# A change to a kernel

A Trainium2 kernel in raw Bass for eight cores. Each change is traced through the code before it is run; then its result is given, and at the end why.

## The inputs

The reference program's inputs, by name, type and shape, before any split over the cores:

~~~text
x: float32 [32, 64, 256]
ctx_512: float32 [32, 64, 64]
L0_attn_q_w: float32 [256, 256]
L0_attn_q_b: float32 [256]
L0_attn_k_w: float32 [256, 256]
L0_attn_k_b: float32 [256]
L0_attn_v_w: float32 [256, 256]
L0_attn_v_b: float32 [256]
L0_attn_o_w: float32 [256, 256]
L0_attn_o_b: float32 [256]
L0_xattn_q_norm_w: float32 [256]
L0_xattn_k_norm_w: float32 [64]
L0_xattn_w_out: float32 [256, 256]
L0_ffn_Wq: float32 [256, 256]
L0_ffn_Wk: float32 [256, 256]
L0_ffn_Wv: float32 [256, 256]
L0_ffn_Wo: float32 [256, 256]
L0_ffn_w_ln1: float32 [256]
L0_ffn_w_ln2: float32 [256]
L0_ffn_Wr: float32 [8, 256]
L0_ffn_Wg: float32 [8, 512, 256]
L0_ffn_Wu: float32 [8, 512, 256]
L0_ffn_Wd: float32 [8, 256, 512]
L1_attn_w_qkv: float32 [384, 256]
L1_attn_b_qkv: float32 [384]
L1_attn_w_out: float32 [256, 256]
L1_attn_b_out: float32 [256]
L1_xattn_Wq: float32 [2048, 256]
L1_xattn_w_kc_q: float32 [16, 128, 192]
L1_xattn_w_kc_kv: float32 [16, 128, 64]
L1_xattn_W_qr: float32 [16, 192, 64]
L1_xattn_W_kr: float32 [16, 64, 64]
L1_xattn_Wo: float32 [256, 2048]
L1_ffn_weight_up: float32 [1024, 256]
L1_ffn_weight_down: float32 [256, 1024]
L1_ffn_norm_weight: float32 [256]
L1_ffn_gamma: float32 [256]
~~~

## The kernel

This version passes the check below. Parts that the changes do not touch are left out, as marked.

~~~python
# ... lines 1 to 5 stand in the diff
ALU = mybir.AluOpType
ACT = mybir.ActivationFunctionType
AX = mybir.AxisListType
F32 = mybir.dt.float32
BF16 = mybir.dt.bfloat16
F32R = mybir.dt.float32r
U32 = mybir.dt.uint32
CORES = 8
B, S, D = 32 // CORES, 64, 256
DC = 64
P = 128
PAIRS = B // 2
TOK = B * S
KC = D // P
E, I = 8, 512
# ... lines 21 to 28 left out
def pieces(widths):
    at, out = 0, {}
# ... lines 31 to 38 left out
EARLY = [("l0_q", 512), ("l0_kv", 1024), ("l0_o", 512), ("x_o", 512),
# ... lines 40 to 50 left out
def shape_tables():
# ... lines 52 to 68 left out
    fold = [(0, 0), (1, 0), (1, 1), (2, 1)]
# ... lines 70 to 78 left out
    def __init__(self, sem, base=0):
        self.sem, self.base = sem, base
def pipelined(eng, groups, per, stages):
    deepest = max(lag for _, lag in stages)
    for unit in range(groups * per + deepest):
# ... lines 84 to 86 left out
def wait_done(eng, sem, unit, times=1):
    eng.wait_ge(sem.sem, sem.base + (unit + 1) * times)
def wait_freed(eng, sem, unit, back, times=1):
    if isinstance(unit, int) and unit < back:
        return
    eng.wait_ge(sem.sem, sem.base + (unit + 1 - back) * times)
def least(value, limit):
    return min(value, limit) if isinstance(value, int) else value
def decoder(nc, dram, out):
    with ExitStack() as ctx:
        def sbuf(name, shape, dt=F32):
            return ctx.enter_context(nc.sbuf_tensor(name, shape, dt))
        def signals_of(prefix, names):
            return {n: Signal(ctx.enter_context(nc.semaphore(f"{prefix}_{n}"))) for n in names.split()}
        def sems(prefix, names):
            return named(**signals_of(prefix, names))
        def part(tensor, widths, at=0):
# ... lines 104 to 108 left out
        XT = sbuf("XT", [P, KC, TOK])
        ctx_tok = sbuf("ctx_tok", [P, PAIRS, DC])
        with nc.sbuf_tensor("big_r", [P, 16384], F32R) as big_r, nc.sbuf_tensor("mid_r", [P, 12288], F32R) as mid_r:
# ... lines 112 to 120 left out
        ones = sbuf("ones", [P, P])
# ... lines 122 to 125 left out
        ps = ctx.enter_context(nc.psum_tensor("ps", [P, 8, 512], F32))
        T, SM = part(tables, TABLES), part(small, SMALL)
        early = part(big, EARLY)
        l1a_all = sbuf("l1a_w", [P, A_O + 2 * D])
        l1a_w = part(l1a_all, L1A[:3] + [("a_o", 2 * D)])
        x_parts = big_r[:, 11008:11008 + 2 * KC * TOK].rearrange("p (n k t) -> p n k t", n=2, k=KC)
# ... lines 132 to 139 left out
        vbd = wk.vbd.rearrange("p (b n) -> p b n", b=2)
# ... lines 141 to 145 left out
        xe = wk.xe.rearrange("p (b k t) -> p b k t", b=2, k=KC)
        head_out = sbuf("head_out", [P, 2, D])
        ld = sems("ld", "x0 xt0 early0 ctx tables causal small early l1a latent_q latent_kq latent_o latent_s ffn expert0 expert1")
        setup = sems("setup", "ones causal ident")
        stored = sems("out", "y")
        POST = "y stats aggr eps rstd xn x_stored ss ms rr xo xtr xe xt_stored"
        def stat_cols(slot, j, n=1):
            return stat[:, slot * 64 + j:slot * 64 + j + n]
        def dve_add_residual(L, i, slot, unit, pair, acc, out_ready, acc_times=1):
# ... lines 155 to 181 left out
        def dve_norm_rms(L, unit, slot, to):
            wait_done(nc.vector, L.s.rstd, unit)
            nc.vector.tensor_scalar(to, xn[:, slot].rearrange("p (a c) -> p a c", a=2), stat_cols(slot, 8), stat_cols(slot, 25),
                                    ALU.subtract, ALU.mult).then_inc(L.s.xo.sem, 1)
        def pool_store_x(L, unit, slot, pair):
            wait_done(nc.gpsimd, L.s.y, unit)
            nc.gpsimd.tensor_tensor(X[:, pair, :], X[:, pair, :], xn[:, slot], ALU.add).then_inc(L.s.x_stored.sem, 1)
# ... lines 189 to 196 left out
        def pool_rms(L, unit, slot):
            wait_done(nc.gpsimd, L.s.ms, unit)
            nc.gpsimd.tensor_tensor(stat_cols(slot, 14), stat_cols(slot, 13), T.negsq, ALU.pow).then_inc(L.s.rr.sem, 1)
# ... lines 200 to 245 stand in the diff
                wait_done(eng, L.s.xo, PAIRS - 1)
        lin = named(kind="lin", bias_x=True, norm=True, rms=1e-5, transposes=False, router=False, xt_scale=None, twice=False, next_eps=1e-5,
                              s=sems("lin", POST + " q_psum kv_psum qb kb vb low ex qk kvz kvz_masked att "
# ... lines 249 to 255 left out
        def lin_pool():
# ... lines 257 to 259 left out
            clear_values_pool(cross)
# ... lines 261 to 275 left out
        def lin_pe():
# ... lines 277 to 280 left out
            def project(i, k):
# ... lines 282 to 317 left out
            def turn(i, k):
# ... lines 319 to 325 left out
            def project_out(i, k):
# ... lines 327 to 360 left out
        def lin_dve():
# ... lines 362 to 383 left out
            def keep_heads(i, k):
# ... lines 385 to 388 left out
                for b in range(2):
                    ins = dve.tensor_tensor(kvz[:, k, 2 * b:2 * b + 2, :], ps[:, 4 + b, 0:272].rearrange("p (h n) -> p h n", h=2),
                                            mask, ALU.mult)
                ins.then_inc(s.kvz_masked.sem, 1)
            def divide(i, k):
# ... lines 394 to 403 left out
                for h in range(2):
                    rec = lin_rec[:, k, 8 * h:8 * h + 8, None].broadcast_to([P, 8, 16])
                    ins = dve.tensor_tensor(an[:, k, h * P:(h + 1) * P].rearrange("p (n e) -> p n e", n=8),
# ... lines 407 to 441 left out
        QUANT = "xw amax gam inv_gam q1 q2 part down own_y"
        def only(names):
            return " ".join(n for n in counted if n not in names.split())
        cross = soft("cross", QUANT + " xn ss ms rr summed k xt_stored x_high qk_psum v_psum xb avT1 routed lg", scale=0.25, rms=1e-5, next_eps=1e-5, xt_scale=SM.ln1, masked=True, v_ahead=None)
        causal_self = soft("self0", QUANT + " summed k y rope qk_t xq kst xb avT1 stats aggr eps rstd xn", scale=0.25, norm=False, rms=1e-5,
                           xt_scale=SM.ln2, router=True, masked=True, twice=True)
# ... lines 448 to 458 left out
        x_high = sbuf("x_high", [P, KC, TOK], F32R)
# ... lines 460 to 464 left out
        logits = sbuf("logits", [P, PAIRS, E])
# ... lines 466 to 473 left out
        TURNED = {"cross": (6, D), "self0": (6, D), "self1": (2, P)}
# ... lines 475 to 490 left out
        def at(L, i, k):
            return 2 * L.upp * i + k, k % 2, 2 * i + k // L.upp, k // L.upp, k % L.upp
# ... lines 493 to 514 left out
        def cross_values_act():
# ... lines 516 to 518 left out
            for p in range(PAIRS):
                for b in range(2):
                    for x in range(2):
                        dst = head_values(cross, p)[64 * x:64 * x + 64, b, :, 16 * x:16 * x + 16]
                        src = ctx_tok[64 * b:64 * b + 64, p, :].rearrange("p (g x d) -> p g x d", g=2, x=2)[:, :, x, :]
                        ins = act.activation(dst, src, ACT.Copy)
# ... lines 525 to 538 left out
        def latent_values_act():
# ... lines 540 to 542 left out
            for p in range(PAIRS):
                for b in range(2):
                    for x in range(2):
                        ins = act.activation(vbd[64 * x:64 * x + 64, p, b * P + 64 * x:b * P + 64 * x + 64],
                                             ctx_tok[64 * b:64 * b + 64, p, :], ACT.Copy)
                ins.then_inc(s.vbd.sem, 1)
        def keep_warm(bank, n):
            for _ in range(n):
                nc.tensor.matmul(ps[:, bank, :], ident_bf[:, :], causal[:, :], start=True, stop=True)
        def soft_pe(L):
            s, pe = L.s, nc.tensor
            def project(i, k):
# ... lines 555 to 592 left out
            def scores(i, k):
# ... lines 594 to 625 left out
            def turn(i, k):
# ... lines 627 to 656 left out
            def values(i, k):
# ... lines 658 to 674 left out
            def turn_heads(i, k):
# ... lines 676 to 682 left out
                bank, wide = TURNED[L.kind]
# ... lines 684 to 686 left out
            def project_out(i, k):
# ... lines 688 to 690 left out
                if L.kind == "latent":
                    if p:
                        wait_freed(pe, s.y, p, 1)
                        keep_warm(7, 6)
# ... lines 695 to 700 left out
                pairs = {"cross": [(avT[:, us, a], early.x_o, a) for a in range(2)],
                         "self0": [(avT[:, us, a], early.f_o, a) for a in range(2)],
                         "self1": [(avT[:, a, 0], l1a_w.a_o, a) for a in range(2)],
                         "latent": [(c_parts[:, a, n], None, (b, n)) for n in range(8) for a, b in PRODUCTS]}[L.kind]
                for n, (lhs, w, at0) in enumerate(pairs):
                    rhs = o_parts[:, at0[0], at0[1]] if w is None else w[:, at0 * D:(at0 + 1) * D]
                    mm = pe.matmul(ps[:, 7, 0:D], lhs, rhs, start=n == 0, stop=n == len(pairs) - 1)
# ... lines 708 to 729 stand in the diff
            s, act = L.s, nc.scalar
            def copy_xt(i, k):
                u, us, p, slot, a = at(L, i, k)
                if a == L.upp - 1:
                    act_copy_xt(L, p, slot)
            def copy_qkv(i, k):
                u, us, p, slot, a = at(L, i, k)
                if a:
                    return
                wait_done(act, s.qk_t if L.kind == "cross" else s.qk_psum, p)
                wait_freed(act, s.scored, p, 2, L.upp)
                if L.kind in ("cross", "self0"):
                    act.activation(qT[:, slot], ps[:, q_bank(L, p), 0:256].rearrange("p (a t) -> p a t", a=2),
                                   ACT.Copy).then_inc(s.q.sem, 1)
                else:
                    for m in range(2):
                        ins = act.activation(qT[:, slot, m], ps[:, 6, m * P:(m + 1) * P], ACT.Identity, bias=SM.l1_qb[:, m:m + 1])
                    ins.then_inc(s.q.sem, 1)
                    wait_freed(act, s.kbd, p, 2)
                    act.activation(kT[:, slot, 0], ps[:, 6, 256:384], ACT.Identity, bias=SM.l1_kb).then_inc(s.k.sem, 1)
            def spread_v(i, k):
# ... lines 751 to 757 left out
                for b in range(2):
                    rb = slice(64 * b, 64 * b + 64)
                    for x in range(2):
                        rx = slice(64 * x, 64 * x + 64)
                        dst = head_values(L, slot)[rx, b, :, 16 * x:16 * x + 16].rearrange("p (c a g) d -> p c a g d", c=2, a=2)
                        src = ps[rb, 5, 256:512].rearrange("p (a c g x d) -> p a c g x d", a=2, c=2, g=2, x=2)
                        for c in range(2):
                            ins = act.activation(dst[:, c], src[:, :, c, :, x, :], ACT.Copy)
# ... lines 766 to 770 left out
            def square(i, k):
                u, us, p, slot, a = at(L, i, k)
                act_square(L, p, slot)
            def copy_pt(i, k):
# ... lines 775 to 777 left out
                act.activation(pT[:, 0:4], ps[:, 2, :].rearrange("p (n t) -> p n t", n=4), ACT.Copy).then_inc(s.ptc0.sem, 1)
                if L.kind in ("self1", "latent"):
                    wait_done(act, s.pt1, u)
                    act.activation(pT[:, 4:8], ps[:, 3, :].rearrange("p (n t) -> p n t", n=4), ACT.Copy).then_inc(s.ptc1.sem, 1)
            def copy_av(i, k):
                u, us, p, slot, a = at(L, i, k)
                if L.kind == "latent":
                    wait_freed(act, s.o, p, 1)
                    act.wait_ge(s.av.sem, s.av.base + 2 * u + 1)
                    act.activation(c_parts[:, 0, 0:4], ps[:, 4, :].rearrange("p (n t) -> p n t", n=4), ACT.Copy).then_inc(s.avT.sem, 1)
                    wait_done(act, s.av, u, 2)
                    act.activation(c_parts[:, 0, 4:8], ps[:, 6, :].rearrange("p (n t) -> p n t", n=4), ACT.Copy).then_inc(s.avT1.sem, 1)
                    return
                wait_done(act, s.avt, u)
                if L.upp == 2:
                    wait_freed(act, s.o, p, 1)
                else:
# ... lines 795 to 817 stand in the diff
        def soft_dve(L):
            s, dve = L.s, nc.vector
            def bank(u):
                return score_banks(L, u).rearrange("p c (n t) -> p c n t", t=64)
            def top(i, k):
                u, us, p, slot, a = at(L, i, k)
                wait_done(dve, s.scored, u)
                dve.tensor_reduce(scores_max[:, us].rearrange("p (c n) -> p c n", c=2), bank(u), AX.X, ALU.max).then_inc(s.maxed.sem, 1)
            def below_top(i, k):
                u, us, p, slot, a = at(L, i, k)
                wait_done(dve, s.maxed, u)
                wait_freed(dve, s.pt1, u, 2)
                dve.tensor_tensor(sd[:, us].rearrange("p (c n t) -> p c n t", c=2, t=64), bank(u),
                                  scores_max[:, us].rearrange("p (c n) -> p c n", c=2)[:, :, :, None].broadcast_to([P, 2, 8, 64]), ALU.subtract).then_inc(s.subbed.sem, 1)
            def inverse_sum(i, k):
                u, us, p, slot, a = at(L, i, k)
# ... lines 834 to 842 left out
            def divide_heads(i, k):
# ... lines 844 to 851 left out
                dst = head_out[:, us, 0:16 * d].rearrange("p (m x d) -> p m x d", x=2, d=d)
                dve.tensor_tensor(dst, out_heads[:, :, 0:2 * d].rearrange("p m (x d) -> p m x d", x=2),
                                  inv[:, :, :, None].broadcast_to([P, 8, 2, d]), ALU.mult).then_inc(s.normed.sem, 1)
            def rotate_q(i, k):
# ... lines 856 to 868 left out
                for m in range(2):
                    ins = dve.tensor_tensor(xq[:, slot, m * P:(m + 1) * P].rearrange("p (c g d) -> p c g d", c=2, g=4),
                                            by_tile(xr)[:, m], by_tile(part2)[:, m], ALU.add)
                ins.then_inc(s.xq.sem, 1)
            def spread_k(i, k):
# ... lines 874 to 876 left out
                for m in range(2):
                    dst = kbd[:, slot, m * 512:(m + 1) * 512].rearrange("p (b g t) -> p b g t", b=2, g=4)
                    keys = ps[:, k_bank(L, p), 256 + m * P:256 + (m + 1) * P].rearrange("p (b t) -> p b t", b=2)[:, :, None, :]
                    ins = dve.tensor_tensor(dst, keys.broadcast_to([P, 2, 4, 64]), mask, ALU.mult)
# ... lines 881 to 886 left out
            def spread_v(i, k):
# ... lines 888 to 893 left out
                for b in range(2):
                    rb = slice(64 * b, 64 * b + 64)
                    for x in range(2):
                        rx = slice(64 * x, 64 * x + 64)
                        dst = head_values(L, slot)[rx, b, :, 8 * x:8 * x + 8]
                        src = ps[rb, 7, 256:320].rearrange("p (g x d) -> p g x d", g=4, x=2)[:, :, x, :]
                        bias = SM.l1_vb[rb].rearrange("p (g x d) -> p g x d", g=4, x=2)[:, :, x, :]
                        ins = dve.tensor_tensor(dst, src, bias, ALU.add)
                ins.then_inc(s.vbd.sem, 1)
            def post(step):
                def stage(i, k):
                    u, us, p, slot, a = at(L, i, k)
                    if a == L.upp - 1:
                        step(p, slot)
                return stage
# ... lines 909 to 914 left out
            def low_part(i, k):
                u, us, p, slot, a = at(L, i, k)
                for half, (copied, bank) in enumerate(((s.avT, 4), (s.avT1, 6))):
                    wait_done(dve, copied, u)
                    dve.tensor_tensor(c_parts[:, 1, 4 * half:4 * half + 4], ps[:, bank, :].rearrange("p (n t) -> p n t", n=4),
                                      c_parts[:, 0, 4 * half:4 * half + 4].bitcast(F32), ALU.subtract).then_inc(c_low.sem, 1)
# ... lines 921 to 925 left out
            stages += [(rotate_q, 0)] if L.kind == "cross" else [(spread_k, g.project)] if L.kind == "self0" else []
            if not L.norm:
                stages += [(post(lambda p, slot: dve_scale_rms(L, p, slot)), g.out + 2),
                           (post(lambda p, slot: dve_mean_square(L, p, slot)), g.out + 1)]
            stages += [(top, g.scores), (below_top, g.scores)]
            stages += ([(copy_pt, g.turn)] if L.kind in ("cross", "self0") else []) + (fold_stage(fold_dve, 0) if L.kind == "self1" else [])
            stages += [(post(add), g.out), (inverse_sum, g.scores)] if L.kind == "latent" else [(divide_heads, g.turn), (post(add), g.out)]
            if L.kind == "cross":
                stages += [(post(lambda p, slot: dve_norm_rms(L, p, slot, two(xo[:, slot], D))), g.out)]
            if L.kind in ("cross", "self1"):
                stages += [(post(lambda p, slot: dve_norm(L, p, slot)), g.out)]
            if L.kind == "latent":
# ... lines 938 to 943 stand in the diff
        def soft_pool(L):
# ... lines 945 to 950 stand in the diff
                    return
                if L.bias_x:
                    pool.tensor_tensor(X[:, p, :], X[:, p, :], SM.l1_ob, ALU.add).then_inc(s.xb.sem, 1)
            def spread_k(i, k):
                u, us, p, slot, a = at(L, i, k)
# ... lines 956 to 960 left out
                for m in range(2 if L.kind == "self0" else 1):
                    n = 2 * heads * 64
                    dst = kbd[:, slot, m * n:(m + 1) * n].rearrange("p (b g t) -> p b g t", b=2, g=heads)
                    keys = kT[:, slot, m].rearrange("p (b t) -> p b t", b=2)[:, :, None, :].broadcast_to([P, 2, heads, 64])
                    ins = pool.tensor_tensor(dst, keys, mask[:, None, :, None].broadcast_to([P, 2, heads, 64]), ALU.mult)
                ins.then_inc(s.kbd.sem, 1)
            def post(step):
                def stage(i, k):
                    u, us, p, slot, a = at(L, i, k)
                    if a == L.upp - 1:
                        step(p, slot)
                return stage
            g = L.lags
            stages = [(load, g.scores)] if L.bias_x else []
            if not L.norm:
                stages += [(post(lambda p, slot: pool_rms(L, p, slot)), g.out + 1)]
            if L.norm:
                stages += [(post(lambda p, slot: pool_rstd(L, p, slot)), g.out)]
# ... lines 979 to 986 stand in the diff
        def cross_keys_dve():
            s, dve = prep.s, nc.vector
            sq, kw, part2 = k_tmp[:, 0], k_tmp[:, 1], k_tmp[:, 2]
# ... lines 990 to 993 left out
            def step(ins):
                n[0] += 1
                ins.then_inc(s.dve_keys.sem, 1)
# ... lines 997 to 1002 left out
            step(dve.tensor_tensor(kw, ctx_tok[:, :, :], r[:, :, None].broadcast_to([P, PAIRS, DC]), ALU.mult))
# ... lines 1004 to 1015 left out
            for x in range(2):
                dve.tensor_tensor(h(rope_w[:, 1])[:, :, x], h(SM.x_qnw)[:, :, 1 - x],
                                  T.sin16[:, None, 8 * x:8 * x + 8].broadcast_to([P, 16, 8]), ALU.mult).then_inc(s.rope_w.sem, 1)
        def cross_keys_pool():
            nc.gpsimd.wait_ge(prep.s.key_ms.sem, prep.s.key_ms.base + 1)
            nc.gpsimd.tensor_tensor(scores_sum[:, 1, 0:PAIRS], scores_sum[:, 0, 0:PAIRS], T.negsq.broadcast_to([P, PAIRS]), ALU.pow).then_inc(prep.s.key_rms.sem, 1)
        prep = named(s=sems("prep", "dve_keys key_ms key_rms keys rope_w"))
        moe = sems("moe", "top idx gap ex one p1 p2 idxf hot hot1 hot2 cw cwe gu silu h h_high h_low w_high w_low w_low_pool down acc")
        WE = sum(w for _, w in EXPERT)
        best = sbuf("best", [P, PAIRS, 8])
        best_at = sbuf("best_at", [P, PAIRS, 8], U32)
        best_f = sbuf("best_f", [P, PAIRS, 8])
        hot = sbuf("hot", [P, 2, PAIRS, E])
        share = sbuf("share", [P, 4, PAIRS])
        cw = sbuf("cw", [P, E, PAIRS])
        cwe = sbuf("cwe", [P, 2, PAIRS])
        raw = [big[:, 4864 + n * WE:4864 + (n + 1) * WE] for n in range(2)]
        w_parts = [mid_r[:, (1 - n) * 2 * WE:(2 - n) * 2 * WE].rearrange("p (n w) -> p n w", n=2) for n in range(2)]
        expert = [[part(w_parts[n][:, x], EXPERT) for x in range(2)] for n in range(2)]
        hidden = big_r[:, 0:16 * GT].rearrange("p (b n m t) -> p b n m t", b=2, n=2, m=4)
        PRODUCTS = ((0, 0), (0, 1), (1, 0))
# ... lines 1037 to 1058 stand in the diff
            for n in range(2):
                dve.tensor_tensor(hot[:, n], iota, best_f[:, :, n:n + 1].broadcast_to([P, PAIRS, E]),
                                  ALU.is_equal).then_inc(moe.hot.sem, 1)
            for n in range(2):
                dve.wait_ge(moe.hot.sem, n + 1)
                dve.tensor_tensor(hot[:, n], hot[:, n], share[:, 2 + n, :, None].broadcast_to([P, PAIRS, E]),
# ... lines 1065 to 1073 stand in the diff
            pe = nc.tensor
            def gate_up(i, k):
                u, us, e, slot, c = moe_place(i, k)
                if c == 0:
                    pe.wait_ge(moe.w_low.sem, e + 2)
                    if e:
                        pe.wait_ge(moe.w_low_pool.sem, 2 * e)
                for m in range(MT):
                    j = MT * u + m
                    wait_freed(pe, moe.h, j, 2)
                    for n, name in enumerate(("gate", "up")):
                        for y, (a, b) in enumerate(PRODUCTS):
                            w = (expert[slot][a].gate, expert[slot][a].up)[n]
                            for kc in range(KC):
# ... lines 1088 to 1093 stand in the diff
                for t in range(GP):
                    j = GP * u + t
                    wait_freed(pe, moe.acc, j, GP)
                    for m in range(MT):
                        if t == 0:
                            pe.wait_ge(moe.h_low.sem, MT * u + m + 1)
                        for y, (a, b) in enumerate(PRODUCTS):
                            mm = pe.matmul(ps[:, 4 + t, 0:D], hidden[:, us, a, m, t * P:(t + 1) * P],
                                           expert[slot][b].down[:, m * D:(m + 1) * D], start=m + y == 0, stop=m + y == MT + 1)
# ... lines 1103 to 1113 stand in the diff
            eng.wait_ge(moe.w_low_pool.sem, 2 * e + 1)
        def moe_act():
            act = nc.scalar
            def gate(i, k):
                u, us, e, slot, c = moe_place(i, k)
                for m in range(MT + 1):
# ... lines 1120 to 1124 left out
                    if m == 0:
                        wait_freed(act, moe.down, u, 2, GP)
                    else:
                        wait_done(act, moe.h, MT * u + m - 1)
                        act.activation(hidden[:, us, 0, m - 1], h_full[:, (m - 1) % 2], ACT.Copy).then_inc(moe.h_high.sem, 1)
                    split_piece(e, m, act, split_high_act)
                    if m == MT and e in (2, 3):
                        ternary_act(e - 2)
            pipelined(act, E // 2, 2 * CHUNKS, [(gate, 0)])
        def moe_dve():
            dve = nc.vector
            def gated(i, k):
                u, us, e, slot, c = moe_place(i, k)
                wait_freed(dve, moe.down, u, 2, GP)
                for m in range(MT + 1):
                    if m < MT:
                        wait_done(dve, moe.silu, MT * u + m)
                        wait_freed(dve, moe.h_low, MT * u + m, 2)
                        dve.tensor_tensor(h_full[:, m % 2], silu[:, m % 2], ps[:, 2 + m % 2, 0:GT], ALU.mult).then_inc(moe.h.sem, 1)
                    if m:
# ... lines 1145 to 1151 stand in the diff
            def accumulate(i, k):
                u, us, e, slot, c = moe_place(i, k)
                if c == 0:
                    dve.wait_ge(moe.cwe.sem, e + 1)
                for t in range(GP):
                    wait_done(dve, moe.down, GP * u + t)
# ... lines 1158 to 1162 left out
            pipelined(dve, E // 2, 2 * CHUNKS, [(gated, 0), (accumulate, 1)])
        PIECES = 3
        piece_of = lambda view, n: view[..., n * WE // PIECES:(n + 1) * WE // PIECES]
        def split_high_act(e, n):
            nc.scalar.wait_ge((ld.expert0, ld.expert1)[e % 2].sem, 16 * (e // 2) + 16)
            nc.scalar.activation(piece_of(w_parts[e % 2][:, 0], n), piece_of(raw[e % 2], n), ACT.Copy).then_inc(moe.w_high.sem, 1)
        def split_low(eng, done, e, n):
            eng.wait_ge(moe.w_high.sem, PIECES * e + n + 1)
            eng.tensor_tensor(piece_of(w_parts[e % 2][:, 1], n), piece_of(raw[e % 2], n),
# ... lines 1172 to 1177 stand in the diff
                    pool.wait_ge(moe.acc.sem, PAIRS * (e - 1))
# ... lines 1179 to 1186 stand in the diff
        norm = named(stats=Signal(moe.top.sem, PAIRS), aggr=Signal(moe.idx.sem, PAIRS), eps=Signal(moe.gap.sem, 1),
                     rstd=Signal(moe.ex.sem, 1), x=Signal(lin.s.an.sem, PAIRS), xtr=Signal(lin.s.atr.sem, PAIRS),
                     xe=Signal(lin.s.anT.sem, PAIRS))
# ... lines 1190 to 1192 left out
        def norm_dve():
            dve = nc.vector
            for p in range(PAIRS):
                dve.bn_stats(norm_stats[:, p], X[:, p, :]).then_inc(norm.stats.sem, 1)
            for p in range(PAIRS):
                dve.wait_ge(norm.stats.sem, norm.stats.base + p + 1)
                dve.bn_aggr(norm_moments[:, p], norm_stats[:, p]).then_inc(norm.aggr.sem, 1)
            dve.wait_ge(norm.aggr.sem, norm.aggr.base + PAIRS)
            dve.tensor_scalar(norm_rstd, norm_moments[:, :, 1], LN_EPS, None, ALU.add).then_inc(norm.eps.sem, 1)
            dve.wait_ge(norm.rstd.sem, norm.rstd.base + 1)
            for p in range(PAIRS):
                dve.tensor_scalar(X[:, p, :], X[:, p, :], norm_moments[:, p, 0:1], norm_rstd[:, p:p + 1], ALU.subtract,
                                  ALU.mult).then_inc(norm.x.sem, 1)
# ... lines 1206 to 1221 left out
        fold = named(**signals_of("fold", "psum act dve kv"), low=Signal(lin.s.low.sem, PAIRS),
                     x_high=Signal(lin.s.kb.sem, PAIRS), x_low=Signal(lin.s.vb.sem, PAIRS))
# ... lines 1224 to 1230 left out
        FOLD_BANKS = (4, 5)
        FOLD_TURNS = [(2, 2), (3, 3), (2, 2), (2, 2), (2, 2), (2, 2), (3, 3)]
        def fold_stage(do, place):
            first = [0]
            for turn in FOLD_TURNS:
                first += [first[-1] + turn[0], first[-1] + sum(turn)]
            stages = []
            for lag in range(0, len(FOLD_TURNS), 2 * PAIRS):
                def stage(i, k, lag=lag):
                    turn = lag + 2 * PAIRS * i + k
                    if turn < len(FOLD_TURNS):
                        for n in range(first[2 * turn + place], first[2 * turn + place + 1]):
                            do(n)
                stages.append((stage, lag))
            return stages
        def fold_pe(n):
            pe = nc.tensor
            kind, at0 = steps[n]
            bank = ps[:, FOLD_BANKS[n % 2], :]
# ... lines 1250 to 1271 left out
        def fold_places(n):
            kind, at0 = steps[n]
            bank = ps[:, FOLD_BANKS[n % 2], :]
# ... lines 1275 to 1307 left out
        def rotate_kv_dve():
# ... lines 1309 to 1312 left out
            for x in range(2):
                dst, src = slice(32 * x, 32 * x + 32), slice(32 - 32 * x, 64 - 32 * x)
# ... lines 1315 to 1407 left out
        tst = sbuf("tst", [P, 10])
# ... lines 1409 to 1438 left out
        def ffn_act():
# ... lines 1440 to 1444 left out
            def gate(p, slot, quad):
# ... lines 1446 to 1448 left out
                for n in range(2):
                    ins = act.activation(sd[:, slot, n * 512:(n + 1) * 512], ps[:, n, :], ACT.Silu, scale=stat_cols(quad, 20))
# ... lines 1451 to 1492 left out
        def ffn_dve():
# ... lines 1494 to 1498 left out
            def low_part(p, slot, quad):
                for half in range(2):
                    dve.wait_ge(s.ptc0.sem, s.ptc0.base + 2 * p + half + 1)
                    high = ffn_pT[:, slot, 0, 4 * half:4 * half + 4]
# ... lines 1503 to 1513 left out
            def norm(p, slot, quad):
                dve_norm(ffn, p, slot)
            run_ffn((ffn_quantize, 1), (low_part, 0), (copy_x, 1), (add, 0), (low_part, 1), (norm, 0), (add, 1), (norm, 1))
        def ffn_pe():
# ... lines 1518 to 1520 left out
            def turn_x(p, slot, quad):
# ... lines 1522 to 1538 left out
            def turn(p, slot, quad):
# ... lines 1540 to 1549 left out
            def down(p, slot, quad):
# ... lines 1551 to 1562 left out
        def _(sp):
            x_rows, x_cols = dram["x"].rearrange("(t p) c -> p t c", p=P), dram["x_t"].rearrange("p (k t) -> p k t", k=KC)
            sp.dma_start(XT[:, :, :], x_cols).then_inc(ld.xt0.sem, 16)
            sp.dma_start(big[:, 0:1536], dram["early"][:, 0:1536]).then_inc(ld.early0.sem, 16)
# ... lines 1567 to 1570 left out
            sp.dma_start(big[:, 1536:4624], dram["early"][:, 1536:]).then_inc(ld.early.sem, 16)
# ... lines 1572 to 1583 left out
            sp.wait_ge(tern.down.sem, 1)
            sp.dma_start(big[:, 12288:], dram["latent"][:, 12288:]).then_inc(ld.latent_q.sem, 16)
            wait_parts(sp, E - 2)
            sp.dma_start(big[:, 4096:7168], dram["latent"][:, 4096:7168]).then_inc(ld.latent_kq.sem, 16)
            sp.wait_ge(moe.down.sem, PAIRS * E)
# ... lines 1589 to 1594 left out
            sp.wait_ge(stored.y.sem, 16 * PAIRS)
        @block.gpsimd
        def _(pool):
# ... lines 1598 to 1603 stand in the diff
            soft_pool(causal_self)
            wait_sublayer(pool, causal_self)
            latent_keys_pool()
            moe_pool()
            pool.wait_ge(moe.acc.sem, PAIRS * E)
            norm_pool()
            pool.wait_ge(norm.xe.sem, norm.xe.base + PAIRS // 2)
            soft_pool(grouped)
            wait_sublayer(pool, grouped)
            pool.memset(wk.vbd, 0.0).then_inc(latent.s.zero.sem, 1)
# ... lines 1614 to 1617 left out
        def _(pe):
            lin_pe()
            pe.wait_ge(ld.early.sem, 16)
            pe.wait_ge(setup.causal.sem, 1)
            pe.wait_ge(setup.ident.sem, 1)
# ... lines 1623 to 1629 stand in the diff
            latent_keys_pe()
            pe.wait_ge(norm.xe.sem, norm.xe.base + PAIRS // 2)
            pe.wait_ge(ld.l1a.sem, 80)
# ... lines 1633 to 1636 left out
            ffn_pe()
        @block.scalar
        def _(act):
# ... lines 1640 to 1647 stand in the diff
            latent_keys_act()
            soft_act(grouped)
            latent_values_act()
# ... lines 1651 to 1654 left out
        def _(dve):
            cross_keys_dve()
            lin_dve()
            soft_dve(cross)
            dve.wait_ge(cross.s.vbd.sem, PAIRS)
            rotate_kv_dve()
            for n in range(2):
                split_low(dve, moe.w_low, 0, n)
# ... lines 1663 to 1670 stand in the diff
            dve.wait_ge(norm.xe.sem, norm.xe.base + PAIRS // 2)
            soft_dve(grouped)
            query_dve()
# ... lines 1674 to 1679 left out
def rows(v):
    return np.broadcast_to(v[None, :], (P, v.shape[0]))
# ... lines 1682 to 1685 left out
def layouts(i):
# ... lines 1687 to 1698 left out
    early = {
# ... lines 1700 to 1718 left out
def tokens_of(i, core):
    own = slice(core * B, (core + 1) * B)
# ... lines 1721 to 1735 left out
~~~

## The check

Each version is built for the chip and then run in the instruction-level simulator with its race detector on. The run must end, and the outputs must be finite and agree with the reference within bounds. A version can fail by a data race, a semaphore race, a deadlock, NaN or inf, wrong values, a read of memory that it has not written, or a refusal by the build. The simulator fills memory that was never written with NaN and refuses most reads of bytes that still belong to an earlier tile. The race detector takes semaphore waits and drains, with what follows from them, as order. Queue order serves between TensorE's matmuls and transposes, except in the row-tile case below; on another engine it does not order a compute instruction's write after an earlier compute instruction's read, whatever the distance. It also counts as data races, when nothing orders them, two engines on one PSUM bank and 32-partition quadrant, reads included; two matmuls from different row tiles of one tiling mode into one bank and quadrant; and two Pool instructions in which different Q7 cores both read or both write the same 16 partitions, the cores being counted from each operand's start partition. A wait on an engine's compute instruction covers its earlier compute instructions. Most reads of SBUF or PSUM bytes last written under another tensor's name are refused, padding included.

## Change 1, to the kernel above

~~~diff
--- before.py
+++ after.py
@@ -1,5 +1,6 @@
 from collections import namedtuple
 from contextlib import ExitStack
+import math
 import numpy as np
 import concourse.bass as bass
 from concourse import mybir
@@ -200,46 +201,48 @@
         def dve_scale_rms(L, unit, slot):
             wait_done(nc.vector, L.s.rr, unit)
             nc.vector.tensor_scalar(xo[:, slot], xn[:, slot], stat_cols(slot, 14), None, ALU.mult).then_inc(L.s.xo.sem, 1)
-        XT_BANK = {"cross": 2, "self1": 6}
+        def xt_bank(L, p):
+            return {"cross": 2, "self0": (5, 3)[p], "self1": 6}[L.kind]
         def pe_transpose_x(L, unit, slot):
             wait_done(nc.tensor, L.s.xo if L.rms else L.s.x_stored, unit)
-            wait_freed(nc.tensor, L.s.xe, unit, 1)
+            if not L.router:
+                wait_freed(nc.tensor, L.s.xe, unit, 1)
             if L.v_ahead is not None:
                 nc.tensor.wait_ge(L.s.vbd.sem, L.s.vbd.base + least(unit + 1 + L.v_ahead, PAIRS))
-            if L.router:
-                wait_freed(nc.tensor, L.s.lg, unit, 1)
             if L.kind == "self1":
                 wait_freed(nc.tensor, fold.x_low, unit, 1)
             src = xo[:, slot] if L.rms else X[:, unit, :]
             for kc in range(KC):
-                mm = nc.tensor.transpose(ps[:, XT_BANK.get(L.kind, 5), kc * P:(kc + 1) * P], src[:, kc * P:(kc + 1) * P], T.ident)
+                mm = nc.tensor.transpose(ps[:, xt_bank(L, unit), kc * P:(kc + 1) * P], src[:, kc * P:(kc + 1) * P], T.ident)
             mm.then_inc(L.s.xtr.sem, 1)
         def act_copy_xt(L, unit, slot):
             wait_done(nc.scalar, L.s.xtr, unit)
-            if L.router:
-                wait_freed(nc.scalar, L.s.xt_stored, unit, 2)
-                wait_freed(nc.scalar, L.s.routed, unit, 2)
             for kc in range(KC):
                 scale = L.xt_scale[:, kc:kc + 1] if L.xt_scale is not None else 1.0
-                dst = xe[:, slot, kc, :] if L.router else x_high[:, kc, unit * P:(unit + 1) * P] if L.kind == "self1" else XT[:, kc, bass.ds(unit * P, P)]
-                a = nc.scalar.activation(dst, ps[:, XT_BANK.get(L.kind, 5), kc * P:(kc + 1) * P], ACT.Copy, scale=scale)
+                dst = x_parts[:, 0, kc, unit * P:(unit + 1) * P] if L.router else x_high[:, kc, unit * P:(unit + 1) * P] if L.kind == "self1" else XT[:, kc, bass.ds(unit * P, P)]
+                a = nc.scalar.activation(dst, ps[:, xt_bank(L, unit), kc * P:(kc + 1) * P], ACT.Copy, scale=scale)
+            a.then_inc((L.s.x_high if L.router else L.s.xe).sem, 1)
+        def act_copy_router_xt(L, unit):
+            wait_done(nc.scalar, L.s.xt_stored, unit)
+            for kc in range(KC):
+                a = nc.scalar.activation(xe[:, unit, kc, :], ps[:, xt_bank(L, unit), kc * P:(kc + 1) * P], ACT.Copy,
+                                         scale=L.xt_scale[:, kc:kc + 1])
             a.then_inc(L.s.xe.sem, 1)
         def dve_low_x(L, unit, slot):
             wait_done(nc.vector, L.s.xe, unit)
             own = slice(unit * P, (unit + 1) * P)
             nc.vector.tensor_tensor(XT_r[:, :, own], ps[:, 6, 0:KC * P].rearrange("p (k t) -> p k t", k=KC),
                                     x_high[:, :, own].bitcast(F32), ALU.subtract).then_inc(fold.x_low.sem, 1)
-        def pool_store_xt(L, unit, slot, pair):
-            wait_done(nc.gpsimd, L.s.xe, unit)
-            high = x_parts[:, 0, :, bass.ds(pair * P, P)]
-            nc.gpsimd.tensor_copy(high, xe[:, slot]).then_inc(L.s.x_high.sem, 1)
-            wait_done(nc.gpsimd, L.s.x_high, unit)
-            nc.gpsimd.tensor_tensor(x_parts[:, 1, :, bass.ds(pair * P, P)], xe[:, slot], high.bitcast(F32),
-                                    ALU.subtract).then_inc(L.s.xt_stored.sem, 1)
+        def dve_store_low_xt(L, unit):
+            wait_done(nc.vector, L.s.x_high, unit)
+            for kc in range(KC):
+                own = slice(unit * P, (unit + 1) * P)
+                ins = nc.vector.scalar_tensor_tensor(out=x_parts[:, 1, kc, own], in0=ps[:, xt_bank(L, unit), kc * P:(kc + 1) * P],
+                                                     scalar=L.xt_scale[:, kc:kc + 1], in1=x_parts[:, 0, kc, own].bitcast(F32),
+                                                     op0=ALU.mult, op1=ALU.subtract)
+            ins.then_inc(L.s.xt_stored.sem, 1)
         def wait_sublayer(eng, L):
             eng.wait_ge(L.s.x_stored.sem, L.s.x_stored.base + PAIRS)
-            if L.router:
-                wait_done(eng, L.s.lg, PAIRS - 1)
             if L.transposes:
                 wait_done(eng, L.s.xt_stored if L.router else L.s.xe, PAIRS - 1)
             elif L.rms:
@@ -708,22 +711,17 @@
                 mm.then_inc(s.o.sem, 1)
             def turn_x(i, k):
                 u, us, p, slot, a = at(L, i, k)
+                if L.kind == "self0":
+                    keep_warm(2, 3)
                 if a == L.upp - 1:
                     pe_transpose_x(L, p, slot)
-            def route(i, k):
-                u, us, p, slot, a = at(L, i, k)
-                wait_done(pe, s.xe, p)
-                pe.wait_ge(s.vbd.sem, s.vbd.base + least(p + 2 + L.v_ahead, PAIRS))
-                for kc in range(KC):
-                    mm = pe.matmul(ps[:, 5, 0:E], xe[:, slot, kc], early.f_r[:, kc * E:(kc + 1) * E], start=kc == 0, stop=kc == 1)
-                mm.then_inc(s.routed.sem, 1)
             g = L.lags
             if L.kind == "latent":
                 run(pe, L, [(turn, g.turn), (scores, g.scores), (project_out, g.out), (latent_values, g.turn)])
                 return
             stages = [(scores, g.scores)] + ([(project, g.project)] if L.kind == "self1" else []) + ([(project_values, g.values_in)] if L.kind != "cross" else [])
             stages += [(turn, g.turn)] + (fold_stage(fold_pe, 0) if L.kind == "self1" else []) + [(turn_heads, g.out)]
-            stages += ([(route, g.route)] if L.router else []) + [(values, g.turn), (project_out, g.out)]
+            stages += [(values, g.turn), (project_out, g.out)]
             stages += [(turn_x, g.turn_x)] + (fold_stage(fold_pe, 1) if L.kind == "self1" else [(project, g.project)])
             run(pe, L, stages)
         def soft_act(L):
@@ -795,23 +793,29 @@
                     wait_freed(act, s.o, p, 2)
                 bank, wide = TURNED[L.kind]
                 act.activation(avT[:, us, 0:wide // P], ps[:, bank, 0:wide].rearrange("p (a t) -> p a t", t=P), ACT.Copy).then_inc(s.avT.sem, 1)
-            def copy_logits(i, k):
-                u, us, p, slot, a = at(L, i, k)
-                wait_done(act, s.routed, p)
-                act.activation(logits[:, p, :], ps[:, 5, 0:E], ACT.Copy).then_inc(s.lg.sem, 1)
+            def copy_router_xt(i, k):
+                u, us, p, slot, a = at(L, i, k)
+                act_copy_router_xt(L, p)
             g = L.lags
             stages = [(spread_v, g.values_in)] if L.kind == "self0" else []
             stages += [(copy_pt, g.turn)] + (fold_stage(fold_act, 0) if L.kind == "self1" else [])
             stages += [(copy_av, g.out)] if L.kind != "latent" else []
-            stages += ([(copy_logits, g.route)] if L.router else []) + ([(square, g.out + 1)] if not L.norm else [])
+            stages += [(square, g.out + 1)] if not L.norm else []
             stages += [(copy_xt, g.turn_x)] if L.transposes else []
+            stages += [(copy_router_xt, g.turn_x + 2)] if L.router else []
+            if L.kind == "self0":
+                stages += [(lambda i, k: k or split_high_act(1, 2), g.out)]
             if L.kind == "cross":
                 stages += [(lambda i, k: k or ternary_sum_act(0), g.scores), (lambda i, k: k or split_high_act(0, 0), g.scores),
                            (lambda i, k: k and split_high_act(0, 1), g.out)]
             stages += [(exponent, g.scores)]
             if L.kind == "self0":
                 stages += [(lambda i, k: k or ternary_sum_act(1), g.project)]
+            if L.kind == "self0":
+                stages += [(lambda i, k: k and split_high_act(1, 1), g.scores)]
             stages += [(copy_av, g.turn)] if L.kind == "latent" else [(copy_qkv, g.project)] if L.kind != "self1" else []
+            if L.kind == "self0":
+                stages += [(lambda i, k: k and split_high_act(0, 2), g.project), (lambda i, k: k and split_high_act(1, 0), g.project)]
             if L.kind == "self1":
                 stages = [(copy_qkv, g.project)] + stages
             run(act, L, stages + (fold_stage(fold_act, 1) if L.kind == "self1" else []))
@@ -938,6 +942,8 @@
                 stages += [(post(ffn_weigh), g.out)]
             if L.kind == "self1":
                 stages += [(spread_v, g.values_in), (post(lambda p, slot: dve_low_x(L, p, slot)), g.turn_x)] + fold_stage(fold_dve, 1)
+            if L.kind == "self0":
+                stages += [(post(lambda p, slot: dve_store_low_xt(L, p)), g.turn_x + 1)]
             if L.kind == "latent":
                 stages += [(low_part, g.turn)]
             run(dve, L, stages)
@@ -945,6 +951,12 @@
             s, pool = L.s, nc.gpsimd
             if L.kind in ("self0", "self1"):
                 clear_values_pool(L)
+            if L.kind == "self0":
+                pool.wait_ge(fold.kv.sem, 4)
+                split_low(pool, moe.w_low_pool, 0, 2)
+                split_low(pool, moe.w_low_pool, 1, 0)
+                split_low(pool, moe.w_low, 1, 1)
+                split_low(pool, moe.w_low_pool, 1, 2)
             def load(i, k):
                 u, us, p, slot, a = at(L, i, k)
                 if a:
@@ -979,8 +991,6 @@
             if L.kind == "self0":
                 stages += [(post(lambda p, slot: pool_store_x(L, p, slot, p)), g.out)]
             stages += [(spread_k, g.project)] if L.kind == "self1" else []
-            if L.router:
-                stages += [(post(lambda p, slot: pool_store_xt(L, p, slot, p)), g.turn_x)]
             if L.kind == "self1":
                 stages += fold_stage(fold_low_pool, 0) + fold_stage(fold_low_pool, 1)
             run(pool, L, stages)
@@ -1037,22 +1047,28 @@
         h_full = wk.kbd[:, 0:2 * GT].rearrange("p (b n) -> p b n", b=2)
         silu = wk.sd.rearrange("p (b n) -> p b n", b=2)[:, :, 0:GT]
         CHUNKS, MT, GP = TOK // GT, I // P, GT // P
-        def route_dve():
+        def route_top_dve(p):
             dve = nc.vector
-            for p in range(PAIRS):
-                dve.max(best[:, p], logits[:, p]).then_inc(moe.top.sem, 1)
-            for p in range(PAIRS):
-                dve.wait_ge(moe.top.sem, p + 1)
-                dve.max_index(best_at[:, p], best[:, p], logits[:, p]).then_inc(moe.idx.sem, 1)
+            dve.wait_ge(causal_self.s.lg.sem, causal_self.s.lg.base + 1)
+            dve.max(best[:, p], logits[:, p]).then_inc(moe.top.sem, 1)
+            dve.wait_ge(moe.top.sem, p + 1)
+            dve.max_index(best_at[:, p], best[:, p], logits[:, p]).then_inc(moe.idx.sem, 1)
+        def route_gap_dve():
+            dve = nc.vector
+            dve.wait_ge(moe.top.sem, PAIRS)
             dve.tensor_tensor(share[:, 0], best[:, :, 1], best[:, :, 0], ALU.subtract).then_inc(moe.gap.sem, 1)
             dve.wait_ge(moe.idx.sem, PAIRS)
             dve.tensor_copy(best_f[:, :, :], best_at[:, :, :]).then_inc(moe.idxf.sem, 1)
+        def route_shares_dve():
+            dve = nc.vector
             dve.wait_ge(moe.ex.sem, 1)
             dve.tensor_scalar(share[:, 1], share[:, 0], 1.0, None, ALU.add).then_inc(moe.one.sem, 1)
             dve.wait_ge(moe.one.sem, 1)
             dve.reciprocal(share[:, 2], share[:, 1]).then_inc(moe.p1.sem, 1)
             dve.wait_ge(moe.p1.sem, 1)
             dve.tensor_tensor(share[:, 3], share[:, 0], share[:, 2], ALU.mult).then_inc(moe.p2.sem, 1)
+        def route_weights_dve():
+            dve = nc.vector
             dve.wait_ge(moe.idxf.sem, 1)
             dve.wait_ge(moe.p2.sem, 1)
             iota = T.iota8[:, None, :].broadcast_to([P, PAIRS, E])
@@ -1065,9 +1081,17 @@
                                   ALU.mult).then_inc(moe.hot1.sem, 1)
             dve.wait_ge(moe.hot1.sem, 2)
             dve.tensor_tensor(cw[:, :, :].rearrange("p e t -> p t e"), hot[:, 0], hot[:, 1], ALU.add).then_inc(moe.cw.sem, 1)
-        def route_act():
-            nc.scalar.wait_ge(moe.gap.sem, 1)
-            nc.scalar.activation(share[:, 0], share[:, 0], ACT.Exp).then_inc(moe.ex.sem, 1)
+        def route_pe():
+            pe, s = nc.tensor, causal_self.s
+            for p in range(PAIRS):
+                wait_done(pe, s.xe, p)
+                for kc in range(KC):
+                    mm = pe.matmul(ps[:, 6, p * E:(p + 1) * E], xe[:, p, kc], early.f_r[:, kc * E:(kc + 1) * E], start=kc == 0, stop=kc == 1)
+            mm.then_inc(s.routed.sem, 1)
+        def copy_logits_act():
+            nc.scalar.wait_ge(causal_self.s.routed.sem, causal_self.s.routed.base + 1)
+            nc.scalar.activation(logits[:, :, :], ps[:, 6, 0:PAIRS * E].rearrange("p (t e) -> p t e", t=PAIRS),
+                                 ACT.Copy).then_inc(causal_self.s.lg.sem, 1)
         def moe_place(i, k):
             return 2 * CHUNKS * i + k, k % 2, 2 * i + k // CHUNKS, k // CHUNKS, k % CHUNKS
         def moe_pe():
@@ -1088,6 +1112,8 @@
                                 mm = pe.matmul(ps[:, 2 * n + m % 2, 0:GT], w[:, kc * I + m * P:kc * I + (m + 1) * P],
                                                x_parts[:, b, kc, c * GT:(c + 1) * GT], start=y + kc == 0, stop=y + kc == 3)
                     mm.then_inc(moe.gu.sem, 1)
+                    if u + m == 0:
+                        route_pe()
             def down(i, k):
                 u, us, e, slot, c = moe_place(i, k)
                 pe.wait_ge(moe.w_low_pool.sem, 2 * e + 1)
@@ -1103,11 +1129,12 @@
                     mm.then_inc(moe.down.sem, 1)
             pipelined(pe, E // 2, 2 * CHUNKS, [(gate_up, 0), (down, 1)])
         def split_piece(e, m, eng, split):
-            if m == 0:
-                if e >= 2:
-                    eng.wait_ge(moe.down.sem, PAIRS * (e - 1))
+            if m == 0 and e == 0:
+                copy_logits_act()
+            if m == 0 and e >= 2:
+                eng.wait_ge(moe.down.sem, PAIRS * (e - 1))
                 split(e, PIECES - 1)
-            elif m < PIECES and e + 1 < E:
+            elif 0 < m < PIECES and 1 <= e < E - 1:
                 split(e + 1, m - 1)
         def wait_parts(eng, e):
             eng.wait_ge(moe.w_low.sem, e + 2)
@@ -1145,7 +1172,16 @@
                         wait_done(dve, moe.h_high, MT * u + m - 1)
                         dve.tensor_tensor(hidden[:, us, 1, m - 1], h_full[:, (m - 1) % 2], hidden[:, us, 0, m - 1].bitcast(F32),
                                           ALU.subtract).then_inc(moe.h_low.sem, 1)
-                    if m == 2 and e + 1 < E:
+                    if u == 0:
+                        if m == 1:
+                            route_top_dve(0)
+                            route_top_dve(1)
+                            route_gap_dve()
+                        if m == 2:
+                            route_shares_dve()
+                        if m == 3:
+                            route_weights_dve()
+                    if m == 2 and 1 <= e < E - 1:
                         if e >= 2:
                             dve.wait_ge(moe.down.sem, PAIRS * (e - 1))
                         split_low(dve, moe.w_low, e + 1, 1)
@@ -1172,6 +1208,8 @@
                               piece_of(w_parts[e % 2][:, 0], n).bitcast(F32), ALU.subtract).then_inc(done.sem, 1)
         def moe_pool():
             pool = nc.gpsimd
+            pool.wait_ge(moe.gap.sem, 1)
+            pool.tensor_tensor(share[:, 0], tst[:, 9:10].broadcast_to([P, PAIRS]), share[:, 0], ALU.pow).then_inc(moe.ex.sem, 1)
             pool.wait_ge(moe.cw.sem, 1)
             for e in range(E):
                 if e >= 2:
@@ -1179,8 +1217,8 @@
                 pool.tensor_copy(cwe[:, e % 2], cw[:, e]).then_inc(moe.cwe.sem, 1)
                 if e >= 2:
                     pool.wait_ge(moe.down.sem, PAIRS * (e - 1))
-                split_low(pool, moe.w_low_pool, e, 2)
-                if e + 1 < E:
+                    split_low(pool, moe.w_low_pool, e, 2)
+                if 1 <= e < E - 1:
                     split_low(pool, moe.w_low_pool, e + 1, 0)
                 if e < 2:
                     ternary_scale_pool(e)
@@ -1598,6 +1636,7 @@
             pool.memset(ones[:, :], 1.0).then_inc(setup.ones.sem, 1)
             pool.memset(tst[:, 6:7], ROUND).then_inc(setup.ones.sem, 1)
             pool.memset(tst[:, 7:8], -ROUND).then_inc(setup.ones.sem, 1)
+            pool.memset(tst[:, 9:10], math.e).then_inc(setup.ones.sem, 1)
             lin_pool()
             soft_pool(cross)
             wait_sublayer(pool, cross)
@@ -1623,7 +1662,7 @@
             soft_pe(cross)
             soft_pe(causal_self)
             ternary_total_pe()
-            wait_sublayer(pe, causal_self)
+            wait_done(pe, causal_self.s.xt_stored, PAIRS - 1)
             moe_pe()
             pe.wait_ge(moe.acc.sem, PAIRS * E)
             norm_pe()
@@ -1640,8 +1679,6 @@
             lin_act()
             soft_act(cross)
             soft_act(causal_self)
-            wait_sublayer(act, causal_self)
-            route_act()
             moe_act()
             act.wait_ge(moe.acc.sem, PAIRS * E)
             norm_act()
@@ -1663,8 +1700,6 @@
             soft_dve(causal_self)
             ternary_mean_dve()
             wait_sublayer(dve, causal_self)
-            route_dve()
-            dve.wait_ge(moe.cw.sem, 1)
             moe_dve()
             dve.wait_ge(moe.acc.sem, PAIRS * E)
             norm_dve()
~~~

### Trace

**Step 1. Hunks in order.**
- `import math`.
- `xt_bank`: self0 turns x into bank 5 (pair 0) or 3 (pair 1). ACT writes `x_parts[:, 0]` (`x_high`), DVE writes `x_parts[:, 1]` (`xt_stored`), ACT then fills `xe` (`xe`). `wait_sublayer` loses its `lg` wait.
- PE: `keep_warm(2, 3)` in self0; `route` removed.
- ACT: `copy_logits` removed, `copy_router_xt` added; `split_high_act` for (0,2), (1,0), (1,1), (1,2) moves into self0.
- DVE: `dve_store_low_xt` at `turn_x + 1`.
- Pool: four early `split_low` calls, one on `moe.w_low`; `pool_store_xt` removed.
- Routing is split into `route_pe` (bank 6), `copy_logits_act`, and DVE pieces in `gated`. The exponential becomes a Pool `pow` on `tst[:, 9:10]`.
- MoE split conditions change; block waits change.

**Step 2. Sizes.** B = 4, PAIRS = 2, TOK = 256. One unit spans 16 heads of 64 keys (`bank(u)` is [P,2,8,64]), so self0 has k = 0, 1 if `upp` is 1, which `avT[:, us, a]` for a = 0, 1 supports. WE is taken as 3072, from gate, up and down of 1024 each. `4*WE = 12288` then equals the width of `mid_r`, so `w_parts[1]` is 0:6144 and `w_parts[0]` is 6144:12288.

**Step 3. Are the readers of one x bank serial?** PE transposes, `xtr`. ACT reads after `wait_done(nc.scalar, L.s.xtr, unit)` and signals `x_high`. DVE reads after `wait_done(nc.vector, L.s.x_high, unit)` and signals `xt_stored`. ACT rereads after `wait_done(nc.scalar, L.s.xt_stored, unit)`. No two engines meet on the bank, which the Trainium skill's PSUM page forbids even for two readers. The lags turn_x, +1, +2 follow this order.

**Step 4. Can PE overwrite bank 3 while ACT still rereads it?** PE enters `moe_pe` on `xt_stored` 2, before `xe` 2. `gate_up` u=0, m=0 writes banks 0 and 2 only (`2 * n + m % 2`). Then `if u + m == 0: route_pe()` waits `xe` for p = 0 and 1. Bank 3 is first written at m=1. Bank 5 is first written by `down`, later still. This closes on `wait_done(pe, s.xe, p)`.

**Step 5. Bank 3 before the pair 1 transpose, and bank 5.** The transpose waits `xo` (self0 has `rms`), which lies behind `rr`, `ms`, the residual and `o` of pair 1, so the pT copies of that pair are past. Bank 5 keeps the `vbd` wait `least(unit + 1 + L.v_ahead, PAIRS)`; `v_ahead` for self0 is unseen. `ternary_total_pe` follows on PE and its bank is left out: bank 3 or 6 there would matter, but nothing printed says so.

**Step 6. keep_warm on bank 2.** ACT reads bank 2 in `copy_pt`. `values` at `g.turn` must hold the pT copies before `turn_x`, whose source `xo` needs a finished `out`; by then both units have passed `turn`. The wait inside `values` is left out, but `pT` feeds its matmuls. The operands `ident_bf` and `causal` are awaited at the start of the PE block after `lin_pe`. This write follows PE's own earlier writes in queue order.

**Step 7. Order of `w_high`.** `split_low` waits `PIECES * e + n + 1`, so ACT must issue (0,2), (1,0), (1,1), (1,2). Iterations: (0,2) and (1,0) at 1+project, (1,1) at 1+scores, (1,2) at out. In one iteration the list order is (1,2), (1,1), (0,2), (1,0). It holds if project < scores and scores + 1 < out. The lag values are left out; a pipeline of project, scores, turn, out fits.

**Step 8. Semaphore race on `w_low`?** DVE makes 1 and 2 with (0,0) and (0,1); Pool makes 3 with (1,1). PE's wait `e + 2 = 2` could be met by one DVE and one Pool increment if unordered. Pool's needs `w_high` 5, which ACT issues at 1+scores, after `exponent(0)`. That reads `sd`, written by DVE's `below_top(0)`, which comes after the DVE splits in its block. A wait on `subbed` covers them. The exponent's own wait is unseen but needed by its data. Pool's increment is therefore third. DVE's next, (2,1), sits in u=1 after `silu`, behind PE's wait for 3.

**Step 9. Counts of the other splits.** `w_low_pool`: (0,2)=1, (1,0)=2, (1,2)=3; then (2,0)=4 at e=1, (2,2)=5 and (3,0)=6 at e=2; last (7,0)=14 at e=6 and (7,2)=15 at e=7. PE waits 2e and 2e+1: 2 and 3 for e=1, 14 and 15 for e=7. ACT after six: e=1 m=1 gives (2,0) as 7, m=2 gives 8, e=2 m=0 gives (2,2) as 9. All agree. (2,0) overwrites the gate piece of expert 0, whose matmuls precede the `gu` of u=1 that ACT waits on.

**Step 10. Deadlock through Pool?** Pool stays in `split_low(..., 1, 2)` until ACT's iteration `out`. Before that ACT needs `avt(0)`, scores and value products; key spreading in self0 is on DVE. Pool's first self0 products are `x_stored` at `out` and `rr` at `out + 1`; ACT's `copy_xt` needs `rr` only at `turn_x`, after `dve_scale_rms` at `out + 2`. The split comes first. `fold.kv` 4 is raised by DVE ahead of self0, as far as `rotate_kv_dve` is placed; its count is unseen.

**Step 11. Routing inside `gated`.** ACT copies logits at e=0, m=0 after `routed`; PE raised that after `gu(0)`, which ACT's gate also needs. DVE m=1 waits `lg`, raises `top` to 2, `idx` to 2, `gap` to 1. Pool waits `gap`, raises `ex`; DVE m=2 waits it; m=3 raises `cw`; MT+1 = 5 trips include m=3. Pool then copies `cwe`, needed by `accumulate` one unit later. No cycle. The `norm` aliases keep bases 2, 2, 1, 1.

**Step 12. The pow.** Base `tst[:, 9:10]` = e, exponent `share[:, 0]` gives exp(gap). Pool reads SBUF only. The memset is ordered before the read: DVE's `wait_sublayer` takes `x_stored` from a later Pool instruction, then `gap` returns to Pool. Whether the ternary code uses column 9 of `tst` is left out.

**Step 13. Operands and overlaps.** `scalar_tensor_tensor` has one PSUM tensor input, as the Trainium skill's PSUM page requires, plus an SBUF pointer scalar and an SBUF tensor, all from partition 0. Its F32R output and its bitcast read stay under `big_r`. `early.f_r` lies in `big` like `hidden` (0:4096), but at 4608:4624, so they share no bytes; besides, ACT's first `hidden` write comes at m=1, after it waited for `routed`, and DVE's follows `h_high`. `KeyError` in `xt_bank`: only cross, self0 and self1 reach `turn_x`, and lin has `transposes=False`.

**Step 14. Writing `mid_r` 0:6144 early.** Its earlier users are left out. ACT's (1,0) follows `exponent(0)` if scores is at most project + 1, hence DVE's earlier work; Pool waits `fold.kv`.

**Step 15. Weighing.** No printed line fails. The riskiest new access is ACT's reread of bank 3 beside the MoE matmuls, closed by `wait_done(pe, s.xe, p)` in `route_pe` ahead of m=1. What remains is a possible data race in unseen bank or `mid_r` use. The forecast is a pass.

Verdict before the run: it passes the check (chance of passing: 71 in 100).

### Result

The version passed the check. It also gave the right result on a Trainium2 chip.

## Why change 1 passed

A near version failed with a data race:

~~~text
PsumBankConflict: PSUM bank conflict (core 0): DVE READ(ps) and the earlier Activation READ(ps) both use PSUM bank 5, partitions 0-31, and nothing orders them: the earlier instruction is Activation instruction #68 and engine DVE is only synchronized with Activation instructions through #66.
Prior Instruction I-2328 : ACT Activation out=[dt.float32@work_set+9408:[[9792, 128], [1, 128]]] in=[dt.float32@ps_set+2688:[[4096, 128], [1, 128]], 0, dt.float32@small_set+1093:[[1929, 128], [1, 1]], 0] func=ActivationFunctionType.Copy  update:S[soft_xe]++1
[cut]
~~~

From that version to this one (the hunks that bear on the fault; 9 others are left out):

~~~diff
--- before.py
+++ after.py
@@ -217,13 +218,14 @@
         def act_copy_xt(L, unit, slot):
             wait_done(nc.scalar, L.s.xtr, unit)
-            if L.router:
-                for kc in range(KC):
-                    a = nc.scalar.activation(x_parts[:, 0, kc, unit * P:(unit + 1) * P], ps[:, xt_bank(L, unit), kc * P:(kc + 1) * P],
-                                             ACT.Copy, scale=L.xt_scale[:, kc:kc + 1])
-                a.then_inc(L.s.x_high.sem, 1)
             for kc in range(KC):
                 scale = L.xt_scale[:, kc:kc + 1] if L.xt_scale is not None else 1.0
-                dst = xe[:, slot, kc, :] if L.router else x_high[:, kc, unit * P:(unit + 1) * P] if L.kind == "self1" else XT[:, kc, bass.ds(unit * P, P)]
+                dst = x_parts[:, 0, kc, unit * P:(unit + 1) * P] if L.router else x_high[:, kc, unit * P:(unit + 1) * P] if L.kind == "self1" else XT[:, kc, bass.ds(unit * P, P)]
                 a = nc.scalar.activation(dst, ps[:, xt_bank(L, unit), kc * P:(kc + 1) * P], ACT.Copy, scale=scale)
+            a.then_inc((L.s.x_high if L.router else L.s.xe).sem, 1)
+        def act_copy_router_xt(L, unit):
+            wait_done(nc.scalar, L.s.xt_stored, unit)
+            for kc in range(KC):
+                a = nc.scalar.activation(xe[:, unit, kc, :], ps[:, xt_bank(L, unit), kc * P:(kc + 1) * P], ACT.Copy,
+                                         scale=L.xt_scale[:, kc:kc + 1])
             a.then_inc(L.s.xe.sem, 1)
         def dve_low_x(L, unit, slot):
@@ -797,8 +794,7 @@
                 bank, wide = TURNED[L.kind]
                 act.activation(avT[:, us, 0:wide // P], ps[:, bank, 0:wide].rearrange("p (a t) -> p a t", t=P), ACT.Copy).then_inc(s.avT.sem, 1)
-            def copy_logits(i, k):
-                u, us, p, slot, a = at(L, i, k)
-                wait_done(act, s.routed, p)
-                act.activation(logits[:, p, :], ps[:, (5, 6)[p], 0:E], ACT.Copy).then_inc(s.lg.sem, 1)
+            def copy_router_xt(i, k):
+                u, us, p, slot, a = at(L, i, k)
+                act_copy_router_xt(L, p)
             g = L.lags
             stages = [(spread_v, g.values_in)] if L.kind == "self0" else []
@@ -807,5 +803,5 @@
             stages += [(square, g.out + 1)] if not L.norm else []
             stages += [(copy_xt, g.turn_x)] if L.transposes else []
-            stages += [(copy_logits, g.route)] if L.router else []
+            stages += [(copy_router_xt, g.turn_x + 2)] if L.router else []
             if L.kind == "self0":
                 stages += [(lambda i, k: k or split_high_act(1, 2), g.out)]
~~~

The riskiest place is the turned x in bank 5 (pair 0) or bank 3 (pair 1). ACT reads it twice and DVE once, and two engines may not read one PSUM bank and 32-partition quadrant at the same time. That rule is in the message and on the PSUM skill page.

In this version the three reads form a chain:
- ACT's copies into `x_parts[:, 0]` raise `x_high`.
- `dve_store_low_xt` waits on `x_high`, reads the bank and raises `xt_stored`.
- `act_copy_router_xt` begins with `wait_done(nc.scalar, L.s.xt_stored, unit)` and only then rereads the bank into `xe`.

The near version raised `x_high` after its first loop and went straight on to copy the same bank into `xe`. DVE's wait on `x_high` did not cover those later copies. The message fits. Instruction #68 reads `ps_set+2688`, which is 5 × 512 + 128: columns 128 to 255 of bank 5, the second half (kc = 1) of the turned x. It updates `soft_xe`, and DVE is synchronized only through #66. #66 is likely the copy that raised `x_high`, and the unnamed DVE reader is likely `dve_store_low_xt`.

Inside `moe_pe`, PE cannot overwrite bank 3 early: `gate_up` at m=0 writes banks 0 and 2, and `route_pe` waits on `xe` before m=1 writes bank 3.

The trace in hindsight. Step 3 decided it, with Step 4 closing the later overwrite.

False: Step 10, "Pool's first self0 products are `x_stored`": `clear_values_pool(L)` comes first, ahead of the splits. The absence of deadlock still holds.

Weak: Step 6 leans on the wait for `xo`, but `keep_warm(2, 3)` is issued before `pe_transpose_x` makes that wait. Only waits that PE made earlier, such as the unseen one in `values`, protect bank 2 from ACT's reads.

Steps 5, 6, 7, 8, 10, 12 and 14 rest partly on left-out lines: `v_ahead`, the bank of `ternary_total_pe`, the lags, the exponent's wait, `fold.kv`, column 9 of `tst`, earlier users of `mid_r`. The pass settles these for the checker; the chip run was also right.

To carry over. When two engines read one PSUM bank and 32-partition quadrant and one of them reads it again, check that the second read waits for the other engine's signal, or that the other engine waits for a signal raised after the second read. A signal raised after the first read does not cover the second.
